# A change to a kernel

A Trainium2 kernel in raw Bass. Each change is traced through the code before it is run; then its result is given, and at the end why.

## The inputs

From the reference program:

~~~python
kernel_name = 'mk_gnn_preln_d4_gnn_r16_e12ce8'
~~~

The reference program's inputs, by name, type and shape:

~~~text
x: float32 [3125, 48]
src: int32 [100000]
dst: int32 [100000]
edge_attr_40: float32 [100000, 40]
edge_weight: float32 [100000]
edge_weight1: float32 [100000, 1]
node_type_119: int32 [3125]
node_vec: float32 [3125]
L0_gnn_Wq: float32 [4, 48, 48]
L0_gnn_gq: float32 [4, 48]
L0_gnn_bq: float32 [4, 48]
L0_gnn_Wk: float32 [4, 48, 48]
L0_gnn_gk: float32 [4, 48]
L0_gnn_bk: float32 [4, 48]
L0_gnn_Wm: float32 [4, 48, 48]
L0_gnn_Wu: float32 [4, 96, 48]
L0_gnn_go: float32 [4, 48]
L0_gnn_bo: float32 [4, 48]
L0_gnn_F1W: float32 [40, 48]
L0_gnn_F1b: float32 [48]
L0_gnn_F2W: float32 [48, 48]
L0_gnn_F2b: float32 [48]
L0_gnn_gn: float32 [48]
L0_gnn_bn: float32 [48]
L0_gnn_emb: float32 [119, 32]
L0_gnn_adapt: float32 [32, 32]
L3_gnn_timestep: float32 [1]
L3_gnn_Wtm: float32 [128, 128]
L3_gnn_btm: float32 [128]
L3_gnn_W_in: float32 [48, 144]
L3_gnn_b_in: float32 [144]
L3_gnn_g_in: float32 [144]
L3_gnn_be_in: float32 [144]
L3_gnn_Wt1: float32 [128, 432]
L3_gnn_bt1: float32 [432]
L3_gnn_Wc1: float32 [144, 432]
L3_gnn_bc1: float32 [432]
L3_gnn_g1: float32 [432]
L3_gnn_be1: float32 [432]
L3_gnn_Wt2: float32 [128, 144]
L3_gnn_bt2: float32 [144]
L3_gnn_Wc2: float32 [432, 144]
L3_gnn_bc2: float32 [144]
L3_gnn_g2: float32 [144]
L3_gnn_be2: float32 [144]
L3_gnn_W_out: float32 [144, 48]
L3_gnn_b_out: float32 [48]
L3_gnn_g_out: float32 [48]
L3_gnn_be_out: float32 [48]
~~~

## The kernel

This version passes the check below. Parts that the changes do not touch are left out, as marked.

~~~python
import math
from contextlib import ExitStack, contextmanager
import numpy as np
import concourse.bass as bass
from concourse import mybir
from concourse.alu_op_type import AluOpType as ALU
ACT = mybir.ActivationFunctionType
F32 = mybir.dt.float32
BF16 = mybir.dt.bfloat16
F8 = mybir.dt.float8e4
I32 = mybir.dt.int32
I16 = mybir.dt.int16
U32 = mybir.dt.uint32
AX = mybir.AxisListType.X
P = 128
N, E, H, RBF, LAYERS, G = 3125, 100000, 48, 40, 4, 32
NB = -(-N // P)
NP = NB * P
# ... lines 19 to 25 left out
KT = NW + 1
# ... lines 27 to 39 left out
H1 = H + 1
GT = H1 + G
# ... lines 42 to 108 left out
def bucket(nc, c, ps, m, a, w, given, list1, list2, wins, ncold, feats, nodes, embp, z, adapt, mult, logm, table0,
# ... lines 110 to 153 left out
    tab0 = m.sb("bk_tab0", [P, NB, GT])
    tab0p = m.sb("bk_tab0p", [P, NB, 3, GT], BF16)
# ... lines 156 to 159 left out
    rest = match[:].rearrange("p r e -> p (r e)").bitcast(F32)[:, 0:NB * GT].rearrange("p (b f) -> p b f", f=GT)
# ... lines 161 to 167 left out
    with stage(nc, "bucket", *names, *[f"attr{k}" for k in range(4)], *[f"landed{k}" for k in range(RG)],
# ... lines 169 to 344 left out
        def _(act):
# ... lines 346 to 369 left out
            def named(q):
                bs = by_four[q]
                act.wait_ge(s_adapted, q + 1)
                act.copy(tab0[:, bs[0]:bs[-1] + 1, H1:GT],
# ... lines 374 to 571 left out
def spill_again(nc, c, ps, m, list1, wins, mask1, mask2, trips, ncold, spill_dst, spill_at, got, pos):
# ... lines 573 to 585 left out
    with stage(nc, "spill_again", "got", "iota", "step", "hot", "sums", "over", "colds") as (
            block, s_got, s_iota, s_step, s_hot, s_sums, s_over, s_colds):
        @block.sync
        def _(sp):
            sp.dma_start(got[:], list1[0:HOT, :].rearrange("(i p k) w -> p i k w", p=P, k=KT)[:, :, NW, R_CW:REC]
# ... lines 591 to 608 left out
        def _(dve):
# ... lines 610 to 615 left out
            link(dve.tensor_tensor(ge[:], bc(got[:, :, 3], KT), along(wins, NB), ALU.is_ge))
            link(dve.tensor_reduce(win[:], ge[:], AX, ALU.add))
            link(dve.tensor_scalar(valid[:], got[:, :, 3], 0.0, None, ALU.is_ge))
            dve.tensor_tensor(hot[:], ge[:, :, 0:NW], ge[:, :, 1:KT], ALU.subtract).then_inc(s_hot, 1)
            link(dve.tensor_copy(spill_at, got[:, :, 2:4]))
            link(dve.tensor_scalar(place[:], got[:, :, 3], 0.0, None, ALU.max))
# ... lines 622 to 665 left out
def node_rows(nc, c, ps, a, layer, h, logm, vec, wqk, wm, wmT, wub, wu, queryp, table, queries, acc, nmax, near, ahead, m):
# ... lines 667 to 681 left out
    both = m.sb("nr_both", [P, NB, W])
# ... lines 683 to 697 left out
    with stage(nc, "node_rows", "w", "vec", "wu", "link", "centred", "scaled", "cols", "turned", "hT", "qk", "got", "sq", "var",
               "std", "both", "rest", "parts", "upper", "wm", "wmT", "wmu", "wu2", "out", "near", "ahead",
               *[f"table{i}" for i in range(NC)]) as (
# ... lines 701 to 703 left out
        def _(sp):
# ... lines 705 to 715 left out
            def write(i):
# ... lines 717 to 720 left out
                for bs, to in homes(s):
                    sp.dma_start(rows(table, bs), to.rearrange("p b i f -> p b (i f)")).then_inc(s_table[i], 16)
                sp.dma_start(rows(queries, s), queryp[:, s].rearrange("p b i f -> p b (i f)")).then_inc(s_out, 16)
            def windows(i):
                for j in range(i + 1):
                    sp.wait_ge(s_table[j], 16 * len(homes(CS[j])))
                for k in FINE_OF[i]:
                    sp.dma_start(near[:, k].rearrange("p i f -> p (i f)"), table[WIN[k]:WIN[k] + P, :]).then_inc(s_near, 16)
# ... lines 729 to 743 left out
        def _(pool):
# ... lines 745 to 748 left out
            pool.memset(acc, 0.0)
# ... lines 750 to 786 left out
        def _(act):
# ... lines 788 to 791 left out
            def got(i):
# ... lines 793 to 812 left out
            for i in range(NC + 2):
                if i < NC:
# ... lines 815 to 818 left out
                    got(i)
# ... lines 820 to 865 left out
                if i:
                    norm(i - 1)
                    parts(i - 1)
def gate_edges(nc, c, ps, m, list1, lists, table0, spill_dst, starts, embp, acc, w1, dead, second, choice):
    list2, spilt, place2, w2 = second
    sel, off, tops, base, wbase = choice
    EARLY, BACK = 12, 8
    TAKE = [range(0, 6), range(6, 12), range(12, 18), range(18, 23), range(23, 28), range(28, 33), range(33, 38)]
    Q = len(TAKE)
    U = Q * NB
    CHUNK = [(0, 8), (8, 20), (20, 32), (32, KT)]
    MAKE = [(side, a, b if side == "s" else min(b, NW)) for a, b in CHUNK for side in ("d", "s")]
    NM = len(MAKE)
    MAKE_AT = [range(NM * q // Q, NM * (q + 1) // Q) for q in range(Q)]
    TURN = [(n, side, range(k, min(k + 4, b))) for n, (side, a, b) in enumerate(MAKE) for k in range(a, b, 4)]
# ... lines 881 to 887 stand in the diff
    W4 = P // 4
    loc, byte = m.sb("gt_loc", [P, 2, KT], I32), m.sb("gt_byte", [P, 2, KT], I32)
    quarter, word = m.sb("gt_quarter", [P, 2, 2, KT], BF16), m.sb("gt_word", [P, 2, 2, KT], I32)
    count = m.sb("gt_count", [P, W4], BF16)
    same = m.sb("gt_same", [P, 2, 12, W4], BF16)
    hot_s, hot_d = m.sb("gt_hot_s", [P, HB, KT, P], F8), m.sb("gt_hot_d", [P, HB, NW, P], F8)
    hotT_s, hotT_d = m.sb("gt_hotT_s", [P, 2, KT, P], F8), m.sb("gt_hotT_d", [P, 2, NW, P], F8)
    emb = m.sb("gt_emb", [P, 2, 6, G])
    prod = m.sb("gt_prod", [P, 2, 6, G])
    dots = m.sb("gt_dots", [P, 2, 6])
    gate = m.sb("gt_gate", [P, 2, 6, H1])
    msg = m.sb("gt_msg", [P, 4, 6, 3, H1])
    names = ["near", "at", "hot", "turned", "copied", "rows", "emb", "prod", "msg", "rest", "split2", "sum", "added",
             "link", "second", "back", "same", "dots", "gate"]
    with stage(nc, "gate", *names, *[f"rec{k}" for k in range(HB)], *[f"outh{k}" for k in range(HB)], "outt0", "outt1",
               "outa0", "outa1", "outa2", *[f"far{k}" for k in range(4)]) as (
            block, s_near, s_at, s_hot, s_turned, s_copied, s_rows, s_emb, s_prod, s_msg, s_rest, s_split2, s_sum,
            s_added, s_link, s_second, s_back, s_same, s_dots, s_gate, *dmas):
        s_rec, s_outh, s_outt, s_outa, s_far = dmas[0:3], dmas[3:6], dmas[6:8], dmas[8:11], dmas[11:15]
        @block.sync
        def _(sp):
            def load(i):
                if i >= HB:
                    sp.wait_ge(s_msg, Q * (i - HB + 1))
                    sp.wait_ge(s_emb, Q * (i - HB + 1))
                    sp.wait_ge(s_at, 4 * (i - HB + 1))
                    sp.wait_ge(s_outa[i % HB], 16 * (i // HB))
                sp.dma_start(rec[:, i % HB].rearrange("p k w -> p (k w)"),
                             list1[P * KT * i:P * KT * (i + 1), :].rearrange("(p k) w -> p (k w)", k=KT)
                             ).then_inc(s_rec[i % HB], 16)
# ... lines 918 to 922 left out
            for i in range(NB):
                flat = lambda v, n: v[:, n].rearrange("p k e -> p (k e)")
                sp.wait_ge(s_rec[i % HB], 16 * (i // HB + 1))
                sp.dma_start(lists["attr"][i].rearrange("p (k f) -> p k f", f=RBF), rec[:, i % HB, :, 0:RBF]
                             ).then_inc(s_outa[i % HB], 16)
                sp.wait_ge(s_hot, NM * (i + 1))
                sp.dma_start(lists["hot_s"][i], flat(hot_s, i % HB)).then_inc(s_outh[i % HB], 16)
                sp.dma_start(lists["hot_d"][i], flat(hot_d, i % HB)).then_inc(s_outh[i % HB], 16)
# ... lines 931 to 933 left out
                if i + HB < NB:
                    load(i + HB)
# ... lines 936 to 938 left out
            for n in range(HB):
                times = (NB - 1 - n) // HB + 1
# ... lines 941 to 946 left out
        def _(pool):
# ... lines 948 to 952 left out
            def remainders(u):
                n, x = len(TAKE[u % Q]), msg[:, u % 4]
                pool.wait_ge(s_msg, u + 1)
                pool.tensor_tensor(x[:, 0:n, 1, :], x[:, 0:n, 0, :], high(x[:, 0:n, 0, :]), ALU.subtract).then_inc(s_rest, 1)
                pool.wait_ge(s_rest, u + 1)
                pool.tensor_tensor(x[:, 0:n, 2, :], x[:, 0:n, 1, :], high(x[:, 0:n, 1, :]), ALU.subtract).then_inc(s_split2, 1)
            def gates(u):
                i, q = divmod(u, Q)
                n, a, b = len(TAKE[q]), TAKE[q][0], TAKE[q][-1] + 1
                pool.wait_ge(s_dots, u + 1)
                pool.tensor_tensor(gate[:, u % 2, 0:n, 0:H], rec[:, i % HB, a:b, R_GATE:R_GATE + H],
                                   bc(dots[:, u % 2, 0:n], H), ALU.add).then_inc(s_gate, 1)
            def store(i):
                pool.indirect_dma_start(list2, bass.IndirectOffsetOnAxis(place2[:, i:i + 1], 0), spilt[:, i, 1:],
                                        None).then_inc(s_second, 16)
            fetch(0)
            pool.iota(base[:], [[P, 32]], base=0, channel_multiplier=0, allow_small_or_imprecise_dtypes=True)
# ... lines 970 to 978 stand in the diff
                    fetch(u // Q + 1)
            remainders(U - 1)
        @block.tensor
        def _(pe):
            def turn_hot(i, x):
                n, side, ks = TURN[x]
                y = NT * i + x
                pe.wait_ge(s_hot, NM * i + n + 1)
                if y >= 2:
                    pe.wait_ge(s_copied, y - 1)
                hot = hot_s if side == "s" else hot_d
                for j, k in enumerate(ks):
                    ins = pe.matmul(ps[:, y % 2, P * j:P * j + P], hot[:, i % HB, k, :], c["identb"][:], start=True, stop=True)
                ins.then_inc(s_turned, 1)
            def rows(i, q, turns):
                u = Q * i + q
                turns = list(turns)
# ... lines 996 to 1003 stand in the diff
                        turn_hot(*turns.pop(0))
                    if k == NW:
                        pe.wait_ge(s_far[i % 4], 16 * (i // 4 + 1))
# ... lines 1007 to 1013 stand in the diff
                ins.then_inc(s_rows, 1)
            def total(i, q):
                u = Q * i + q
                pe.wait_ge(s_split2, u + 1)
# ... lines 1018 to 1024 stand in the diff
                for x in TURN_OF[q]:
                    turn_hot(0, x)
            pe.wait_ge(s_near, 16 * NW)
            for u in range(U + 3):
                i, q = divmod(u, Q)
                turns = []
                if q and i + 1 < NB:
                    turns = [(i + 1, x) for x in TURN_OF[q - 1]]
                elif not q and 0 < i < NB:
                    for x in TURN_OF[Q - 1]:
                        turn_hot(i, x)
                if u < U:
                    rows(i, q, turns)
                if u >= 3:
                    total(*divmod(u - 3, Q))
        @block.scalar
        def _(act):
# ... lines 1042 to 1051 left out
            def emb_in(u):
# ... lines 1053 to 1056 left out
                for j, k in enumerate(TAKE[q]):
                    ins = act.mul(emb[:, u % 2, j, :], ps[:, 4 + u % 2, G * j:G * j + G], rec[:, i % HB, k, R_CW:R_CW + 1])
# ... lines 1059 to 1062 left out
            for u in range(U):
# ... lines 1064 to 1072 left out
        def _(dve):
            link = Link(dve, s_link)
            def at_nodes(i):
                at = i % 2
                dve.wait_ge(s_rec[i % HB], 16 * (i // HB + 1))
                if i >= 2:
                    dve.wait_ge(s_hot, NM * (i - 1))
                dve.tensor_scalar(loc[:, 0, :], rec[:, i % HB, :, R_SRC], -float(P * i), None, ALU.add).then_inc(s_at, 1)
                dve.tensor_tensor(loc[:, 1, :], rec[:, i % HB, :, R_DST], starts, ALU.subtract).then_inc(s_at, 1)
                dve.tensor_scalar(dead[:, i, :], rec[:, i % HB, :, R_SRC], 0.0, -BIG, ALU.is_lt, ALU.mult).then_inc(s_at, 1)
                dve.wait_ge(s_at, 4 * i + 3)
                dve.tensor_tensor(w1[:, i, :], rec[:, i % HB, :, R_W1], dead[:, i, :], ALU.add).then_inc(s_at, 1)
# ... lines 1085 to 1090 left out
                    side, a, b = MAKE[n]
                    m, v = NM * i + n, "sd".index(side)
                    if m >= 2:
                        dve.wait_ge(s_hot, m - 1)
                    dve.tensor_tensor(same[:, m % 2, 0:b - a, :], along(count[:], b - a),
                                      bc(quarter[:, i % 2, v, a:b], W4), ALU.is_equal).then_inc(s_same, 1)
            def one_hots(i, ns):
                for n in ns:
                    side, a, b = MAKE[n]
                    m, v = NM * i + n, "sd".index(side)
                    if n == 0 and i >= HB:
                        dve.wait_ge(s_outh[i % HB], 32 * (i // HB))
                        dve.wait_ge(s_sum, Q * (i - HB + 1))
                    dve.wait_ge(s_same, m + 1)
                    to = (hot_s if side == "s" else hot_d)[:, i % HB, a:b, :].bitcast(I32)
                    dve.tensor_tensor(to, same[:, m % 2, 0:b - a, :], bc(word[:, i % 2, v, a:b].bitcast(F32), W4), ALU.mult
# ... lines 1107 to 1113 stand in the diff
                dve.wait_ge(s_prod, u + 1)
# ... lines 1115 to 1121 stand in the diff
                dve.tensor_tensor(msg[:, u % 4, 0:n, 0, :], got[:, :, 0:H1], gate[:, u % 2, 0:n, :], ALU.mult
# ... lines 1123 to 1129 stand in the diff
            link(dve.tensor_copy(sel[:], bc(tops[0:3 * KT], P)))
            link(dve.tensor_scalar(off[:], c["ident"][:], 1.0, BIG, ALU.subtract, ALU.mult))
            link(dve.memset(wbase[:], 2.0 ** 20))
            link(dve.tensor_copy(wbase[:, 0:KT], starts))
            link(dve.memset(acc[:], 0.0))
            link(dve.memset(gate[:], 1.0))
            link(dve.tensor_copy(count[:], c["iota"][:, 0:W4]))
            at_nodes(0)
            dve.wait_ge(s_at, 4)
            for n in range(0, NM, 2):
                same_quarter(0, range(n, n + 2))
# ... lines 1141 to 1148 stand in the diff
                            at_nodes(i + 1)
# ... lines 1150 to 1155 stand in the diff
K1, KH = H1, 2 * H1
HT = 5
def attend(nc, c, ps, m, lists, table, near, hotT_s, hotT_d, queryp, dead, sel, acc, nmax, spill_dst, cold):
    ready, cold_list, cold_mask, queries = cold
    COLD_AT = 4, 6, 8
    TAKE = [range(0, 10), range(10, 20), range(20, 29), range(29, KT)]
    Q = len(TAKE)
    U = Q * NB
    RG = [range(k, min(k + 4, KT)) for k in range(0, KT, 4)]
    NR = len(RG)
    R_AT = [(8, NR), (0, 3), (3, 6), (6, 8)]
    LAG = 2 * Q + 2
    TOPS = [NR * i + R_AT[q][1] for i in range(NB) for q in (1, 2, 3, 0)]
    VB = 4
    far = m.sb("at_far", [P, 4, 3, KH], BF16)
    attr = m.sb("at_attr", [P, 2, KT, RBF])
    hot_s = m.sb("at_hot_s", [P, 2, KT, P], F8)
    key = m.sb("at_key", [P, 2, 10, H1])
# ... lines 1174 to 1188 left out
    with stage(nc, "attend", *names, *rings) as (
            block, s_keys, s_rowk, s_key, s_dot, s_score, s_split, s_turned, s_rows, s_laid, s_top, s_max, s_mgot, s_shift,
            s_prob, s_h, s_val, s_rest, s_split2, s_sum, s_added, s_link, s_minus, s_others, s_cold, s_coldi, s_coldr, *dmas):
        s_attr, s_hots, s_hotT, s_far = dmas[0:2], dmas[2:4], dmas[4:4 + HT], dmas[4 + HT:8 + HT]
        @block.sync
        def _(sp):
# ... lines 1195 to 1211 left out
            def last(i, h):
                if h == 0 and i >= 2:
                    sp.wait_ge(s_sum, Q * (i - 1))
                sp.dma_start(*half(hot_s[:, i % 2], lists["hot_s"][i], P, h)).then_inc(s_hots[i % 2], 16)
            def in_step(u, h):
                v = u - LAG - 3 + h
                if h == 0 and u < U:
# ... lines 1219 to 1235 left out
        def _(pool):
            def fetch(i):
                if i >= 4:
                    pool.wait_ge(s_h, Q * (i - 3))
                pool.indirect_dma_start(far[:, i % 4].rearrange("p i f -> p (i f)"), None, table,
                                        bass.IndirectOffsetOnAxis(spill_dst[:, i:i + 1], 0)).then_inc(s_far[i % 4], 16)
            def fetch_cold():
                idx = ready["idx"]
                pool.wait_ge(s_coldi, 2)
                pool.indirect_dma_start(ready["got"][:].rearrange("p n f -> p (n f)"), None, table,
# ... lines 1246 to 1264 left out
            for u in range(U + LAG + 2):
                i, q = divmod(u, Q)
                if 0 <= u - LAG - 2 < U:
                    remainders(u - LAG - 2)
                if u < U:
# ... lines 1270 to 1276 left out
        def _(pe):
# ... lines 1278 to 1281 left out
            def keys(i, q):
# ... lines 1283 to 1289 left out
                for j, k in enumerate(TAKE[q]):
                    if k == NW:
                        pe.wait_ge(s_far[i % 4], 16 * (i // 4 + 1))
                    for n in range(3):
                        where, what = place(i, k, n, 0)
                        pe.matmul(ps[:, 0, H1 * j:H1 * j + H1], where, what, start=(n == 0), stop=(n == 2))
# ... lines 1296 to 1322 left out
            def values(i, q):
# ... lines 1324 to 1326 left out
                for j, k in enumerate(TAKE[q]):
                    for n in range(3):
                        where, what = place(i, k, n, H1)
                        ins = pe.matmul(ps[:, 5, H1 * j:H1 * j + H1], where, what, start=(n == 0), stop=(n == 2))
                ins.then_inc(s_h, 1)
            def total(i, q):
                v = Q * i + q
                pe.wait_ge(s_split2, v + 1)
                if q == 0:
                    pe.wait_ge(s_hots[i % 2], 32 * (i // 2 + 1))
                    if i:
                        pe.wait_ge(s_added, i)
                for j, k in enumerate(TAKE[q]):
                    ins = pe.matmul(ps[:, 6, 0:3 * H1], hot_s[:, i % 2, k, :], high(val[:, v % VB, j].rearrange("p n f -> p (n f)")),
                                    start=(k == 0), stop=(k == KT - 1))
                ins.then_inc(s_sum, 1)
            for u in range(U + LAG + 3):
# ... lines 1344 to 1354 left out
                if 0 <= u - LAG < U:
# ... lines 1356 to 1363 left out
        def _(act):
# ... lines 1365 to 1400 left out
            for u in range(U + LAG + 2):
# ... lines 1402 to 1404 left out
                if 0 <= u - LAG - 1 < U:
                    weigh(*divmod(u - LAG - 1, Q))
                if u < U:
# ... lines 1408 to 1414 left out
        def _(dve):
# ... lines 1416 to 1469 left out
            def add(i):
                dve.wait_ge(s_sum, Q * (i + 1))
                dve.tensor_reduce(acc[:, i, :], ps[:, 6, 0:3 * H1].rearrange("p (n f) -> p f n", f=H1), AX, ALU.add
                                  ).then_inc(s_added, 1)
            dve.memset(minus_big[:], -BIG).then_inc(s_minus, 1)
            for u in range(U + LAG + 4):
# ... lines 1476 to 1478 left out
                if 1 <= u <= U:
# ... lines 1480 to 1494 left out
def cold_gate(nc, c, ps, m, list1, table0, embs, mask, trips, base, acc, w2, starts, lists, w1_2):
# ... lines 1496 to 1504 left out
    got, emb = m.sb("cg_got", [P, 3, GT], BF16), m.sb("cg_emb", [P, 3, G], BF16)
    row, erow = m.sb("cg_row", [P, GT]), m.sb("cg_erow", [P, G])
    prod, dot = m.sb("cg_prod", [P, G]), m.sb("cg_dot", [P, 1])
    msg, hot = m.sb("cg_msg", [P, H1]), m.sb("cg_hot", [P, P])
    with stage(nc, "cold_gate", "rec", "idx", "rows", "step", "hot", "sum", "passed", "made2", "turned2",
# ... lines 1510 to 1523 left out
        def _(pool):
            with pool.Fori(0, trips_of(pool, trips, 0)) as i:
                pool.wait_ge(s_idx, i + 1)
                pool.sem_inc(s_passed, 1)
                pool.indirect_dma_start(got[:].rearrange("p n f -> p (n f)"), None, table0,
# ... lines 1529 to 1550 left out
        def _(dve):
# ... lines 1552 to 1557 left out
            with dve.Fori(0, trips_of(dve, trips, 0)) as i:
# ... lines 1559 to 1571 left out
                link(dve.tensor_tensor(row[:], got[:, 0, :], got[:, 1, :], ALU.add))
                link(dve.tensor_tensor(row[:], row[:], got[:, 2, :], ALU.add))
                link(dve.tensor_tensor(erow[:], emb[:, 0, :], emb[:, 1, :], ALU.add))
                link(dve.tensor_tensor(erow[:], erow[:], emb[:, 2, :], ALU.add))
                link(dve.tensor_tensor(prod[:], row[:, H1:GT], erow[:], ALU.mult))
# ... lines 1577 to 1583 left out
                a = acc[:, bass.ds(b, 1), :].rearrange("p o f -> p (o f)")
                dve.tensor_tensor(a, a, ps[:, 0, 0:H1], ALU.add).then_inc(s_step, 1)
def cold_rows(m, width):
    return {"rec": m.sb("cold_rec", [P, width]), "none": m.sb("cold_none", [P, 1]), "idx": m.sb("cold_idx", [P, 2], U32),
            "got": m.sb("cold_got", [P, 3, KH], BF16), "other": m.sb("cold_other", [P, 3, H1], BF16)}
def cold_update(nc, c, ps, m, ready, rows, table, dots, mask, trips, base, acc, nmax, h, tmp, recip, vec, wu):
    bits, PER, FREE = 5, 16, 4
    rec, none, idx, got, other = (ready[k] for k in ("rec", "none", "idx", "got", "other"))
# ... lines 1592 to 1600 left out
    both = m.sb("nu_both", [P, NB, K])
    xT = m.sb("nu_xT", [K, NP])
    mean, var = m.sb("nu_mean", [P, NB]), m.sb("nu_var", [P, NB])
    with stage(nc, "cold_update", "rec", "idx", "rows", "step", "out", "laid", "max", "prob", "turned", "copied", "sum", "acc", "passed", "ready",
               "link", "gap", "kept", "msg", "flipped", "xT", "up", "leak", "left", "mid", "sq", "var", "std") as (
            block, s_rec, s_idx, s_rows, s_step, s_out, s_laid, s_max, s_prob, s_turned, s_copied, s_sum, s_acc, s_passed, s_ready,
            s_link, s_gap, s_kept, s_msg, s_flipped, s_xT, s_up, s_leak, s_left, s_mid, s_sq, s_var, s_std):
# ... lines 1608 to 1615 left out
        def _(pool):
            pool.memset(both[:, :, H:64], 0.0).then_inc(s_gap, 1)
            with pool.Fori(0, trips_of(pool, trips, 0)) as i:
                pool.wait_ge(s_idx, i + 1)
                pool.sem_inc(s_passed, 1)
                pool.indirect_dma_start(got[:].rearrange("p n f -> p (n f)"), None, table,
# ... lines 1622 to 1627 left out
        def _(pe):
# ... lines 1629 to 1635 left out
            def turned(g):
# ... lines 1637 to 1639 left out
                pe.wait_ge(s_msg, chunk + 1)
# ... lines 1641 to 1695 left out
        def _(dve):
            dve.sem_inc(s_ready, 1)
            with dve.Fori(0, trips_of(dve, trips, 0)) as i:
# ... lines 1699 to 1703 left out
                link(dve.tensor_tensor(row[:], got[:, 0, :], got[:, 1, :], ALU.add))
                link(dve.tensor_tensor(row[:], row[:], got[:, 2, :], ALU.add))
# ... lines 1706 to 1731 left out
                a = acc[:, bass.ds(b, 1), :].rearrange("p o f -> p (o f)")
# ... lines 1733 to 1758 left out
            link(dve.tensor_scalar(recip, acc[:, 0:NB, H], 1e-10, None, ALU.max))
            link(dve.reciprocal(recip, recip))
            for s in CS:
                dve.tensor_tensor(both[:, s, 64:K], acc[:, s, 0:H], bc(recip[:, s], H), ALU.mult).then_inc(s_msg, 1)
# ... lines 1763 to 1769 left out
def sum_rows(m, name, width):
    return {"rec": m.sb(f"{name}_rec", [P, width]), "none": m.sb(f"{name}_none", [P, 1]), "idx": m.sb(f"{name}_idx", [P, 1], U32),
            "got": m.sb(f"{name}_got", [P, 3, H1], BF16)}
class ColdSums:
    SEMS = ("rec", "idx", "rows", "step", "out", "laid", "max", "prob", "turned", "copied", "sum", "acc", "passed", "ready")
    PER, FREE, BITS = 11, 4, 6
    def __init__(self, c, ps, m, name, ready, rows, words, mask, trips, n_trips, base, acc, nmax, table, bank):
        self.c, self.ps, self.rows, self.words, self.mask, self.trips, self.n_trips = c, ps, rows, words, mask, trips, n_trips
        self.base, self.acc, self.nmax, self.table, self.bank = base, acc, nmax, table, bank
        self.rec, self.none, self.idx, self.got = (ready[k] for k in ("rec", "none", "idx", "got"))
# ... lines 1780 to 1794 left out
    def fetch(self, pool):
        with pool.Fori(0, self.count(pool)) as i:
            pool.wait_ge(self.s_idx, i + 1)
            pool.sem_inc(self.s_passed, 1)
            pool.indirect_dma_start(self.got[:].rearrange("p n f -> p (n f)"), None, self.table,
# ... lines 1800 to 1803 left out
        c, ps, k = self.c, self.ps, self.bank
# ... lines 1805 to 1816 left out
    def softmax(self, dve):
        c, ps, k, rec, none, got, row, out_of = self.c, self.ps, self.bank, self.rec, self.none, self.got, self.row, self.out_of
        w_from, w_to, w_score = self.words
        dve.sem_inc(self.s_ready, 1)
        with dve.Fori(0, self.count(dve)) as i:
# ... lines 1822 to 1826 left out
            link(dve.tensor_tensor(row[:], got[:, 0, :], got[:, 1, :], ALU.add))
            link(dve.tensor_tensor(row[:], row[:], got[:, 2, :], ALU.add))
# ... lines 1829 to 1849 left out
            a = self.acc[:, bass.ds(b, 1), :].rearrange("p o f -> p (o f)")
# ... lines 1851 to 1853 left out
def sum_edges(nc, c, ps, m, cold, acc, x, h, tmp, recip):
# ... lines 1855 to 1862 left out
    with stage(nc, "sum_edges", "wide", "done", "moved", "step", "low", "exp", *[f"{k}_{i}" for i in range(2) for k in ColdSums.SEMS]
# ... lines 1864 to 1878 left out
        def _(pe):
# ... lines 1880 to 1883 left out
            for g, bs in enumerate(groups):
                for j, b in enumerate(bs):
                    ks = touch(b)
                    for k in ks:
                        w, at = WEND[k] - WIN[k], P - (WIN[k] - P * b)
                        ins = pe.matmul(ps[:, 6 + g, H1 * j:H1 * j + H1], wide[0:w, at:at + P], acc[0:w, k, :], start=(k == ks[0]),
# ... lines 1890 to 1898 left out
        def _(dve):
# ... lines 1900 to 1904 left out
            link(dve.tensor_scalar(recip[:, rest], acc[:, FINE:NW, H], 1e-30, None, ALU.max))
# ... lines 1906 to 1909 left out
            dve.tensor_tensor(h[:, rest, :], acc[:, FINE:NW, 0:H], bc(recip[:, rest], H), ALU.mult)
# ... lines 1911 to 1917 left out
def weigh_edges(nc, c, ps, m, lists, table, w1, w1_2, sel, off, nmax, prob, spill_src, far, hotT_next, hot_next,
# ... lines 1919 to 1921 left out
    J = NB + 1
# ... lines 1923 to 1935 left out
    with stage(nc, "weigh", "split", "turned", "rows", "laid", "top", "max", "got", "shift", "prob", "link",
               "clear", "far", "next", "table", *[f"in{k}" for k in range(R)]) as (
# ... lines 1938 to 1955 left out
        def _(pool):
            pool.wait_ge(s_table, 16)
            for k in range(NW):
                pool.indirect_dma_start(far[:, k].rearrange("p n f -> p (n f)"), None, table,
# ... lines 1960 to 1996 left out
        def _(act):
            act.dma_start(table.rearrange("(b p) w -> p b w", p=P), hp[:].rearrange("p b i f -> p b (i f)")).then_inc(s_table, 16)
# ... lines 1999 to 2043 left out
def gather_sums(nc, c, ps, m, lists, far, hotT, hot, hp, prob, acc, table, cold):
    TAKE = [range(0, 10), range(10, 20), range(20, 29), range(29, NW)]
    Q = len(TAKE)
    J = NB + 1
    U = Q * J
    PB = 10
    VB = (0, 1, 6, 7)
    SL, SV, LAG = hot.shape[1], 6, 4
# ... lines 2052 to 2055 left out
    with stage(nc, "sums1", "zero", "h", "val0", "val1", "rest", "split2", "sum", "out", "crec", "cstep", "cidx", "crows", *[f"src{k}" for k in range(SL)],
# ... lines 2057 to 2075 left out
        def _(pool):
            for v in range(U):
                n, x = len(TAKE[v % Q]), val[:, v % SV]
                if v == CROWS:
                    pool.wait_ge(s_cidx, 2)
                    for one, _, _, _ in cold:
                        pool.indirect_dma_start(one["got"][:].rearrange("p n f -> p (n f)"), None, table,
# ... lines 2083 to 2087 left out
        def _(pe):
            def values(j, q):
# ... lines 2090 to 2094 left out
                for x, k in enumerate(TAKE[q]):
                    for n in range(3):
                        where, what = ((hotT[:, j % SL, k, :], hp[:, j, n, :]) if j < NB else (c["identb"][:], far[:, k, n, :]))
                        ins = pe.matmul(ps[:, VB[v % 4], H1 * x:H1 * x + H1], where, what, start=(n == 0), stop=(n == 2))
# ... lines 2099 to 2113 left out
            for u in range(U + LAG):
                if u < U:
# ... lines 2116 to 2119 left out
        def _(act):
            for v in range(1, U, 2):
# ... lines 2122 to 2129 left out
        def _(dve):
# ... lines 2131 to 2152 left out
            for v in range(U + 2):
                if v == CIDX:
                    cold_tiles()
                if v < U and v % 2 == 0:
# ... lines 2157 to 2159 left out
            dve.wait_ge(s_sum, U)
            for g in range(-(-NW // PB)):
                n = min(PB, NW - PB * g)
                dve.tensor_copy(acc[:, PB * g:PB * g + n, :],
# ... lines 2164 to 2173 left out
def rows_of_edges(sp, lists, ring, s_in, s_used):
    for x in range(NP3 * NB):
# ... lines 2176 to 2178 left out
        sp.dma_start(ring[:, x % 4, 0:P * (b - a)], lists["hot_s"][i][:, P * a:P * b]).then_inc(s_in[x % 4], 16)
# ... lines 2180 to 2189 left out
def count_edges(nc, c, m, ps, lists, spill_at, C, spare, top):
    ACT_BANKS = 4
    DVE_BANKS = len(BANKS) - ACT_BANKS
    SL, HELD = 3, 23
# ... lines 2194 to 2205 left out
    with stage(nc, "count", "iota", "none", "made", "spilt", "used", "copied", "copied_v", *[f"in{k}" for k in range(SL)]) as (
            block, s_iota, s_none, s_made, s_spilt, s_used, s_copied, s_copied_v, *s_in):
        @block.sync
        def _(sp):
            for i in range(NB):
                if AFTER[i] is not None:
                    sp.wait_ge(s_used, NW * (AFTER[i] + 1))
                for side, name in enumerate(("hot_s", "hot_d")):
# ... lines 2214 to 2407 left out
def first_nodes(nc, m, a, h, tmp, acc, recip, vec, wu):
    mean, var = m.sb("fn_mean", [P, NB]), m.sb("fn_var", [P, NB])
    with stage(nc, "first_nodes", "step", "rows", "var", "std", "gap") as (block, step, s_rows, s_var, s_std, s_gap):
# ... lines 2411 to 2423 left out
        def _(dve):
            link = Link(dve, step)
            link(dve.tensor_scalar(recip[:], acc[:, 0:NB, H], 1e-8, None, ALU.max))
            link(dve.reciprocal(recip[:], recip[:]))
            link(dve.tensor_tensor(tmp[:], acc[:, 0:NB, 0:H], bc(recip[:], H), ALU.mult))
# ... lines 2429 to 2441 left out
def first_part(nc, c, m, ps, a, x, h, tmp, table0, embs, embp, mult, logm, list1, lists, spill_dst, starts, mask, trips, base, w1,
               dead, sel, off, second, w1_2, choice):
    table = nc.dram_tensor("table", [NP, 3 * KH], BF16).ap()
    queries = nc.dram_tensor("queries", [NP, 3 * H1], BF16).ap()
    rows_of = lambda t: t.rearrange("(b p) w -> p b w", p=P)
    acc = m.sb("acc", [P, 32, H1])
# ... lines 2448 to 2450 left out
    with ExitStack() as ctx0:
        gate_edges(nc, c, ps, Memory(nc, ctx0), list1, lists, table0, spill_dst, starts, embp, acc, w1, dead, second, choice)
    with ExitStack() as ctx0:
        cold_gate(nc, c, ps, Memory(nc, ctx0), list1, table0, embs, mask, trips, base, acc, second[3], starts, lists, w1_2)
# ... lines 2455 to 2459 left out
    with ExitStack() as ctx0:
        first_nodes(nc, Memory(nc, ctx0), a, h, tmp, acc, recip, vec, wu)
    with nc.Fori(0, LAYERS) as layer:
        with ExitStack() as ctx0:
            ready = cold_rows(Memory(nc, ctx0), REC)
            with ExitStack() as ctx2:
# ... lines 2466 to 2470 left out
                with ExitStack() as ctx3:
                    node_rows(nc, c, ps, a, layer, h, logm[:], vec, wqk, wm, wmT, wub, wu, queryp, table, queries, acc[:], nmax[:],
                              near, first, Memory(nc, ctx3))
                attend(nc, c, ps, t, lists, table, near, hotT_s, hotT_d, queryp, dead, sel, acc, nmax, spill_dst,
                       (ready, list1[COLD:COLD + P, :], mask, queries))
            with ExitStack() as ctx2:
                cold_update(nc, c, ps, Memory(nc, ctx2), ready, list1[COLD:COLD + CAP + P, :], table, queries, mask, trips, base, acc,
                            nmax, h, tmp, recip[:], vec, wu)
def second_part(nc, c, ctx, ps, x, h, tmp, lists, list1, list2, w1, w1_2, w2, sel, off, wbase, mask, mask2, trips):
    m = Memory(nc, ctx)
    table = nc.dram_tensor("table1", [NP, 3 * H1], BF16).ap()
    acc, nmax = m.sb("acc1", [P, 64, H1]), m.sb("nmax1", [P, 64])
# ... lines 2483 to 2487 left out
    with ExitStack() as ctx0:
# ... lines 2489 to 2493 left out
        with stage(nc, "rows1", "step", "var", "std", "clear", "one") as (block, step, s_var, s_std, s_clear, s_one):
            @block.gpsimd
            def _(pool):
                pool.memset(tab[:, :, H:H1], 1.0).then_inc(s_one, 1)
                pool.memset(acc[:], 0.0).then_inc(s_clear, 1)
# ... lines 2499 to 2522 left out
    with ExitStack() as ctx0:
# ... lines 2524 to 2526 left out
        with ExitStack() as ctx1:
            weigh_edges(nc, c, ps, Memory(nc, ctx1), lists, table, w1, w1_2, sel, off, nmax, prob[:], spill_src[:], far, hotT, hot,
                        hp)
        with ExitStack() as ctx1:
            gather_sums(nc, c, ps, Memory(nc, ctx1), lists, far, hotT, hot, hp, prob, acc, table,
                        [(ready[0], list1[COLD:COLD + P, :], (R_SRC, R_W1), mask), (ready[1], list2[COLD2:COLD2 + P, :], (1, 0), mask2)])
    with ExitStack() as ctx0:
        t = Memory(nc, ctx0)
        cold = [ColdSums(c, ps, t, "cs1", ready[0], list1[COLD:COLD + CAP + P, :], (R_SRC, R_DST, R_W1), mask, trips, 1, wbase, acc,
                         nmax, table, 0),
                ColdSums(c, ps, t, "cs2", ready[1], list2[COLD2:COLD2 + CAP2 + P, :], (1, 2, 0), mask2, trips, 3, wbase, acc, nmax,
                         table, 3)]
        sum_edges(nc, c, ps, t, cold, acc, x[:], h[:], tmp[:], recip[:])
def needed(eng, many):
    return eng.If(eng.value_load(many[0:1, 0:1], min_val=0, max_val=1) > 0)
class Left:
    RING = 5
# ... lines 2544 to 2555 left out
    def products(self, pe, out, rows, *sems, C=None):
        landed, s_pieces, s_added = sems[0:self.RING], *sems[self.RING:]
        pe.sem_inc(s_pieces, self.RING)
        pe.sem_inc(s_added, 1)
        with pe.Fori(0, NB) as d:
            pe.wait_ge(s_added, d + 1)
# ... lines 2562 to 2569 left out
def degrees(nc, c, m, ps, C, dinv, many, again, left, top, x, h, tmp, start):
# ... lines 2571 to 2610 left out
    with ExitStack() as ctx, stage(nc, "deg_left", *Left.SEMS) as (block, *sems):
        s_added = sems[-1]
# ... lines 2613 to 2622 left out
        def _(dve):
            with needed(dve, many):
                with dve.Fori(0, NB) as d:
                    dve.wait_ge(sems[Left.RING], d * NB + (NB + Left.RING))
                    o = dinv[:, bass.ds(d, 1)]
                    dve.tensor_scalar(o, ps[:, 5, 0:1], 1.0, None, ALU.add).then_inc(s_added, 1)
# ... lines 2629 to 2639 left out
    def __init__(self, c, ps, m, name, y, sq, rows, loads, relu_before=False, relu_after=False, eps=1e-5):
        self.c, self.ps, self.y, self.sq, self.rows, self.loads = c, ps, y, sq, rows, loads
# ... lines 2642 to 2686 left out
class Spread:
# ... lines 2688 to 2691 left out
        self.nc, self.c, self.ps, self.C, self.dinv, self.many, self.left = nc, c, ps, C, dinv, many, left
# ... lines 2693 to 2699 left out
    def run(self, name, g, out, start, norm, more):
        nc, ps, C, parts, scaled, dinv = self.nc, self.ps, self.C, self.parts, self.scaled, self.dinv
# ... lines 2702 to 2705 left out
        with stage(nc, name, "scaled", "p0", "rest", "p1", "split", "summed", "added", "step", "more", "extra", *Norm.SEMS,
                   *Left.SEMS) as (
                block, s_scaled, s_p0, s_rest, s_p1, s_split, s_summed, s_added, s_step, s_more, s_extra, *sems):
# ... lines 2709 to 2724 left out
            def _(dve):
# ... lines 2726 to 2757 left out
                for n, bs in enumerate(ENDS):
                    for d in bs:
                        dve.wait_ge(s_summed, d + 1)
                        dve.tensor_reduce(out[:, d, :], ps[:, d % AHEAD, 0:3 * H].rearrange("p (k f) -> p f k", f=H), AX, ALU.add
                                          ).then_inc(s_added, 1)
                    dve.wait_ge(s_added, bs[-1] + 1)
# ... lines 2764 to 2778 left out
            def _(pe):
# ... lines 2780 to 2791 left out
                for d in range(AHEAD, NB):
                    if norm is not None and d in norm.SUM_AT:
                        norm.total(pe, norm.SUM_AT.index(d))
                    pe.wait_ge(s_added, d - AHEAD + 1)
# ... lines 2796 to 2808 left out
def steps(nc, m, ps, C, dinv, many, left, h, spare, start, count):
# ... lines 2810 to 2818 left out
    with stage(nc, "steps", "scaled", "rest", "upper", "last", "summed", "added", "step", "more",
               *[f"{k}_{t}" for t in range(count) for k in Left.SEMS]) as (
            block, s_scaled, s_rest, s_upper, s_last, s_summed, s_added, s_step, s_more, *sems):
# ... lines 2822 to 2834 left out
        def _(dve):
# ... lines 2836 to 2857 left out
            def end(t, n):
                bs = GROUPS[n]
                for d in bs:
                    y = NB * t + d
                    dve.wait_ge(s_summed, y + 1)
                    dve.tensor_reduce(h[:, d, :], ps[:, y % AHEAD, 0:3 * H].rearrange("p (k f) -> p f k", f=H), AX, ALU.add
                                      ).then_inc(s_added, 1)
                dve.wait_ge(s_added, NB * t + bs[-1] + 1)
# ... lines 2866 to 2880 left out
        def _(pe):
# ... lines 2882 to 2889 left out
            for t in range(count):
                for d in range(AHEAD):
                    if t:
                        pe.wait_ge(s_added, NB * t + d - AHEAD + 1)
# ... lines 2894 to 2907 left out
                for d in range(AHEAD, NB):
                    pe.wait_ge(s_added, NB * t + d - AHEAD + 1)
# ... lines 2910 to 2922 left out
def batch_norm(nc, c, ps, name, y, sq, gain, bias, before, relu_before=False, relu_after=False, eps=1e-5):
# ... lines 2924 to 2970 left out
def wide_layer(nc, c, m, ps, y, memory, z, wide, spare, eps=1e-5):
    PER, J = 2, C9 // MC
# ... lines 2973 to 2982 left out
    with stage(nc, "wide_layer", "w0", "w1", "turned", "copied", "mixed", "relu", "step", "mean", "squared", "var", "root", "fold",
               "summed", "added", "rows", "taken", "ones") as (
            block, s_w0, s_w1, s_turned, s_copied, s_mixed, s_relu, s_step, s_mean, s_squared, s_var, s_root, s_fold, s_summed,
            s_added, s_rows, s_taken, s_ones):
        s_w = (s_w0, s_w1)
        @block.sync
        def _(sp):
            for j in range(1, J):
                if j >= 2:
                    sp.wait_ge(s_added, S_ * (j - 1))
# ... lines 2993 to 2995 left out
        def _(pe):
# ... lines 2997 to 3016 left out
            def sum_up(j):
# ... lines 3018 to 3021 left out
                for q, bs in enumerate(sums):
                    x = S_ * j + q
                    if x >= 2:
                        pe.wait_ge(s_added, x - 1)
# ... lines 3026 to 3040 left out
        def _(act):
# ... lines 3042 to 3072 left out
            for j in range(J):
# ... lines 3074 to 3078 left out
                if j:
                    act.wait_ge(s_added, S_ * j)
# ... lines 3081 to 3085 left out
        def _(dve):
            link = Link(dve, s_step)
            dve.memset(ones, 1.0).then_inc(s_ones, 1)
            for j in range(J):
# ... lines 3090 to 3104 left out
                for q, bs in enumerate(sums):
# ... lines 3106 to 3108 left out
                    if j == 0:
                        dve.tensor_copy(o, p).then_inc(s_added, 1)
                    else:
                        dve.tensor_tensor(o if j + 1 < J else y[:, bs[0]:bs[-1] + 1, :], o, p, ALU.add).then_inc(s_added, 1)
# ... lines 3113 to 3207 left out
def last_nodes(nc, m, ps, a, te, x, h, tmp, kept, w_in):
# ... lines 3209 to 3220 left out
    with stage(nc, "last_nodes", "step", "angles", "weights", "w_in", "added", "kept", "var", "std", "turn", "sin", "mixed", "relu", "rows",
               "time", "te") as (block, step, s_angles, s_weights, s_w_in, s_added, s_kept, s_var, s_std, s_turn, s_sin, s_mixed,
                                 s_relu, s_rows, s_time, s_te):
        @block.sync
        def _(sp):
# ... lines 3226 to 3230 left out
            sp.wait_ge(s_added, 1)
# ... lines 3232 to 3252 left out
        def _(dve):
            link = Link(dve, step)
            dve.tensor_tensor(x[:], x[:], h[:], ALU.add).then_inc(s_added, 1)
            dve.wait_ge(s_added, 1)
# ... lines 3257 to 3284 left out
def network(nc, m, ps, a, o):
# ... lines 3286 to 3288 left out
    lists = {"hot_s": nc.dram_tensor("rows_src", [NB, P, KT * P], F8).ap(),
             "hotT_s": nc.dram_tensor("rows_src_t", [NB, P, KT * P], F8).ap(),
             "hot_d": nc.dram_tensor("rows_dst", [NB + 1, P, NW * P], F8).ap(),
             "hotT_d": nc.dram_tensor("rows_dst_t", [NB + 1, P, NW * P], F8).ap(),
             "attr": nc.dram_tensor("attr", [NB, P, KT * RBF], F32).ap()}
    table0 = nc.dram_tensor("table0", [NP, 3 * GT], BF16).ap()
# ... lines 3295 to 3398 left out
        network(nc, Memory(nc, ctx), ctx.enter_context(nc.psum_tensor("banks", [P, 8, 512], F32)), a, o)
# ... lines 3400 to 3402 left out
~~~

## The check

Each version is built for the chip and then run in the instruction-level simulator with its race detector on. The run must end, and the outputs must be finite and agree with the reference within bounds. A version can fail by a data race, a semaphore race, a deadlock, NaN or inf, wrong values, a read of memory that it has not written, or a refusal by the build. The simulator fills memory that was never written with NaN and refuses most reads of bytes that still belong to an earlier tile.

## Change 1, to the kernel above

~~~diff
--- before.py
+++ after.py
@@ -881,7 +881,7 @@
     NT = len(TURN)
     TURN_OF = [[x for x, (n, _, _) in enumerate(TURN) if n in MAKE_AT[q]] for q in range(Q)]
     NEEDS = [1 + max(x for x, (_, _, ks) in enumerate(TURN) if any(k in ks for k in take)) for take in TAKE]
-    HB = 3
+    HB, GOT = 3, (2, 3, 7)
     near = m.sb("gt_near", [P, NW, 3, GT], BF16)
     far = m.sb("gt_far", [P, 4, 3, GT], BF16)
     rec = m.sb("gt_rec", [P, HB, KT, REC])
@@ -970,9 +970,9 @@
             for i in range(EARLY):
                 store(i)
             for u in range(U):
+                gates(u)
                 if u:
                     remainders(u - 1)
-                gates(u)
                 if EARLY + u < NB:
                     store(EARLY + u)
                 if u % Q == 0 and u // Q + 1 < NB:
@@ -996,8 +996,9 @@
                 if turns:
                     turn_hot(*turns.pop(0))
                 pe.wait_ge(s_copied, NT * i + NEEDS[q])
+                if u >= 3:
+                    pe.wait_ge(s_msg, u - 2)
                 if u >= 2:
-                    pe.wait_ge(s_msg, u - 1)
                     pe.wait_ge(s_emb, u - 1)
                 for j, k in enumerate(TAKE[q]):
                     if j and j % 2 == 0 and turns:
@@ -1007,7 +1008,7 @@
                     for n in range(3):
                         where, table = ((hotT_d[:, i % 2, k, :], near[:, k, n, :]) if k < NW else
                                         (c["identb"][:], far[:, i % 4, n, :]))
-                        pe.matmul(ps[:, 2 + u % 2, GT * j:GT * j + GT], where, table, start=(n == 0), stop=(n == 2))
+                        pe.matmul(ps[:, GOT[u % 3], GT * j:GT * j + GT], where, table, start=(n == 0), stop=(n == 2))
                     for n in range(3):
                         ins = pe.matmul(ps[:, 4 + u % 2, G * j:G * j + G], hotT_s[:, i % 2, k, :],
                                         embp[:, i, G * n:G * n + G], start=(n == 0), stop=(n == 2))
@@ -1018,7 +1019,7 @@
                 if q == 0 and i >= 2:
                     pe.wait_ge(s_added, i - 1)
                 for j, k in enumerate(TAKE[q]):
-                    ins = pe.matmul(ps[:, 6 + i % 2, 0:3 * H1], hot_s[:, i % HB, k, :],
+                    ins = pe.matmul(ps[:, 6, 3 * H1 * (i % 2):3 * H1 * (i % 2) + 3 * H1], hot_s[:, i % HB, k, :],
                                     high(msg[:, u % 4, j].rearrange("p n f -> p (n f)")), start=(k == 0), stop=(k == KT - 1))
                 ins.then_inc(s_sum, 1)
             for q in range(Q):
@@ -1107,7 +1108,7 @@
                                       ).then_inc(s_hot, 1)
             def dot_products(u):
                 n = len(TAKE[u % Q])
-                got = ps[:, 2 + u % 2, 0:GT * n].rearrange("p (j f) -> p j f", f=GT)
+                got = ps[:, GOT[u % 3], 0:GT * n].rearrange("p (j f) -> p j f", f=GT)
                 dve.wait_ge(s_emb, u + 1)
                 dve.tensor_tensor(prod[:, u % 2, 0:n, :], got[:, :, H1:GT], emb[:, u % 2, 0:n, :], ALU.mult
                                   ).then_inc(s_prod, 1)
@@ -1115,7 +1116,7 @@
                 dve.tensor_reduce(dots[:, u % 2, 0:n], prod[:, u % 2, 0:n, :], AX, ALU.add).then_inc(s_dots, 1)
             def message(u):
                 n = len(TAKE[u % Q])
-                got = ps[:, 2 + u % 2, 0:GT * n].rearrange("p (j f) -> p j f", f=GT)
+                got = ps[:, GOT[u % 3], 0:GT * n].rearrange("p (j f) -> p j f", f=GT)
                 dve.wait_ge(s_gate, u + 1)
                 if u >= 4:
                     dve.wait_ge(s_sum, u - 3)
@@ -1123,7 +1124,7 @@
                                   ).then_inc(s_msg, 1)
             def add(i):
                 dve.wait_ge(s_sum, Q * (i + 1))
-                dve.tensor_reduce(acc[:, i, :], ps[:, 6 + i % 2, 0:3 * H1].rearrange("p (n f) -> p f n", f=H1), AX, ALU.add
+                dve.tensor_reduce(acc[:, i, :], ps[:, 6, 3 * H1 * (i % 2):3 * H1 * (i % 2) + 3 * H1].rearrange("p (n f) -> p f n", f=H1), AX, ALU.add
                                   ).then_inc(s_added, 1)
             link(dve.tensor_tensor(tops[:], c["ident"][:, 0:KT], c["ident"][:, KT:2 * KT], ALU.add))
             link(dve.tensor_tensor(tops[:], tops[:], c["ident"][:, 2 * KT:3 * KT], ALU.add))
@@ -1141,8 +1142,6 @@
                 one_hots(0, range(n, n + 2))
             for u in range(U + 4):
                 i, q = divmod(u, Q)
-                if 1 <= u <= U:
-                    message(u - 1)
                 if u < U:
                     if i + 1 < NB:
                         if q == 0:
@@ -1150,6 +1149,9 @@
                             dve.wait_ge(s_at, 4 * (i + 2))
                         same_quarter(i + 1, MAKE_AT[q])
                         one_hots(i + 1, MAKE_AT[q])
+                if 1 <= u <= U:
+                    message(u - 1)
+                if u < U:
                     dot_products(u)
                 if u >= Q + 3 and (u - 3) % Q == 0:
                     add((u - 3) // Q - 1)
~~~

### Trace

1. The diff, hunk by hunk.
 - `HB, GOT = 3, (2, 3, 7)`: adds a tuple of PSUM banks and leaves HB as it was.
 - Pool loop: `gates(u)` moves ahead of `remainders(u - 1)`. Touches gate, dots, rec, msg, s_dots, s_gate, s_msg, s_rest, s_split2.
 - PE `rows`: the s_msg wait becomes `u - 2` from u = 3. The s_emb wait stays `u - 1` from u = 2.
 - `rows` output: bank `2 + u % 2` becomes `GOT[u % 3]`.
 - PE `total` output: banks 6 and 7 become bank 6 alone, at columns 0..146 or 147..293.
 - `dot_products` and `message`: they read `GOT[u % 3]`.
 - `add`: it reads the matching half of bank 6.
 - DVE loop: `message(u - 1)` moves behind the one-hot work, still ahead of `dot_products(u)`.

2. Is the three-bank ring of `rows` safe? u = 0, 1, 2, 3 use banks 2, 3, 7, 2. `rows` at u = 3 waits `s_msg, 1`, so message(0) has read bank 2. For dot_products(0), message(0) waits `s_gate, 1`; that gate waited `s_dots, 1`, and the reduce behind it waited `s_prod, 1`. Both readers are therefore done. A middle trip u = 50 uses bank GOT[2] = 7 and waits s_msg 48, which is message(47), and 47 % 3 = 2. The last trip u = U-1 waits s_msg U-3, which is message(U-4), in the same residue. The emb banks 4 and 5 keep period 2 and s_emb `u - 1`, so emb_in(u-2) is done. Width: 6 * GT = 6 * 81 = 486 columns, inside 512. The ring holds.

3. Does the Pool swap let `gates(u)` overwrite a gate slot still being read? Slot u % 2 was last read by message(u-2). In Pool order, trip u-1 ran `remainders(u - 2)`, whose first line is `pool.wait_ge(s_msg, u - 1)` once its argument is put in, so message(u-2) had completed. For u = 0 and 1 the only earlier write is `link(dve.memset(gate[:], 1.0))`, ahead of the first dots on DVE. After the loop `remainders(U - 1)` still follows gates(U-1). This closes.

4. Do the swaps build a cycle? DVE trip u runs message(u-1), needing s_gate u from gates(u-1). That gate needs dots(u-1) from DVE trip u-1. `gates(u)` needs dots(u), which needs emb(u) and therefore rows(u). PE has by then passed total(u-4), which needs s_split2 u-3 from remainders(u-4), issued in Pool trip u-3. Message(u-1) waits s_sum `u - 4`, that is total(u-5), at PE trip u-2. Every dependency points backwards. The waits inside `emb_in` and `fetch` are left out.

5. Does the later message starve the one-hots at a tile's start? At u = Q*i with Q = 7, one_hots(i+1, [0]) waits `s_sum >= Q * (i - 1)`. Take i = 3: s_sum 14, total(13), which needs message(13). DVE at trip 21 has already issued message(19). at_nodes(4) needs the load of record tile 4, whose sync wait on s_msg is for Q * (4 - 3 + 1) = 14. Also past. MAKE_AT over NM = 8 gives sizes 1,1,1,1,1,1,2, so two `same` slots serve. `dve.wait_ge(s_hot, m - 1)` for m = 7 of a tile waits for six of that tile's one-hots, already issued. No stall arises.

6. Do prod and dots lose their order by the new placement? Message(u-1), with its wait s_gate u, still stands ahead of dot_products(u). That gate had waited for dots(u-1), so the reads of the slots used at u-2 are over as well. The wait stays in place.

7. Two accumulation groups in bank 6: does the second `start` spoil the first? total(i, 0) with k = 0 clears the written bits of the whole bank in the written quadrants, not the data (the Trainium skill, PSUM page). All of group i's matmuls, up to total(i, 6), precede total(i+1, 0) in PE order, and matmuls complete in order. Group i takes no more additions, so its sums stay right. The columns 0..146 and 147..293 are disjoint, and 294 fits in 512. The values hold.

8. What orders `add(i)` on DVE against `total(i+1, ...)` on PE, now in the same bank? Take i = 2. `add(2)` is issued when (u-3)//7 - 1 = 2 with (u-3) % 7 = 0, so at u = 24. It waits `s_sum, Q * (i + 1)` = 21, which is total(20). It reads bank 6, columns 0..146. Tile 3's totals are v = 21..27. total(21) waits `s_split2, 22` and, since q = 0 and i = 3, `pe.wait_ge(s_added, i - 1)` = 2, which means add(0) and add(1) only. It writes bank 6, columns 147..293.

9. Could another chain order them? total(21) stands in PE trip 24, behind rows(24). rows(24) waits s_msg 22, which is message(21), from DVE trip 22, before add(2). remainders(21) likewise needs only message(21). So nothing makes total(21) wait for add(2). In the other direction, add(2) follows dot_products(24), which needs emb(24) and rows(24); rows(24) comes before total(21) on PE. So add(2) does not wait for total(21). After rows(24), PE runs total(21), then rows(25), which needs s_msg 23, already posted at DVE trip 23, then total(22), which needs message(22), also from trip 23. Those writes and add(2)'s read are unordered both ways.

10. Did the old layout have this pair? It had add(2) on bank 6 and total(21) on bank 7, with bank 6 next written by total(28) under `s_added >= 3`. The column ranges remain ordered by that wait, but the bank is now shared. The PSUM page says a TensorE write and a VectorE read of one bank and quadrant at once is a collision even at disjoint columns, and asks for semaphores by bank. Both accesses span all 128 partitions, so every quadrant is shared.

11. First and last occurrences. add(0) at u = 10 waits s_sum 7; total(7) at PE trip 10 has i = 1, so `if q == 0 and i >= 2` gives no s_added wait at all. The first unordered pair is already there, and it recurs at each tile boundary up to add(NB-2). add(NB-1) has no later total beside it.

12. Weighing. The bank ring, the Pool swap and the DVE swap close. The merged accumulator bank leaves add(i) and total(i+1, ...) unordered in bank 6 from the first tile on. The sums themselves stay right, so wrong values are not the expected sign, and no cycle was found. The actual overlap depends on timing, but no wait excludes it. The forecast is a PSUM bank conflict between the DVE reduce and the PE matmuls, reported as a race.

Verdict before the run: it fails with a data race (chance of passing: 13 in 100).

### Result

The version failed with a data race.

~~~text
PsumBankConflict: PSUM bank conflict (core 0): DVE READ(banks) and the earlier PE WRITE(banks) both use PSUM bank 6, partitions 0-31, and nothing orders them: the earlier instruction is PE instruction #4858 and engine DVE is only synchronized with PE instructions through #4852.
Prior Instruction I-17009 :  PE Matmult out=[dt.float32@banks_set+3219:[[4096, 128], [1, 147]]] in=[dt.bfloat16@sb_gt_msg_set+6763:[[7056, 128], [2, 147]], dt.float8e4@sb_gt_hot_s_set+5504:[[14592, 128], [1, 128]]] start_tensor_calc=False stop_tensor_calc=False tile_size=(128, 128) tile_position=(0, 0)  update:S[gate_sum]++1
Current Instruction I-29120 : DVE TensorReduce wait:S[gate_sum]>=7 out=[dt.float32@sb_acc_set:[[1568, 128], [1, 49]]] in=[dt.float32@banks_set+3072:[[4096, 128], [1, 49], [49, 3]]] op=AluOpType.add axis=AxisListType.X  update:S[gate_added]++1
~~~

## Trying a fix

Step 11 names this pair: the reduce waiting `gate_sum` >= 7 is `add(0)`, and #4858, writing 147 columns at 3219 = 3072 + 147 in bank 6, is the last matmul of `total(7)`, beyond the #4852 to which DVE is synchronized.

~~~diff
--- before.py
+++ after.py
@@ -1017,6 +1017,6 @@
                 u = Q * i + q
                 pe.wait_ge(s_split2, u + 1)
-                if q == 0 and i >= 2:
-                    pe.wait_ge(s_added, i - 1)
+                if q == 0 and i:
+                    pe.wait_ge(s_added, i)
                 for j, k in enumerate(TAKE[q]):
                     ins = pe.matmul(ps[:, 6, 3 * H1 * (i % 2):3 * H1 * (i % 2) + 3 * H1], hot_s[:, i % HB, k, :],
~~~

`total(i, 0)` now waits until `add(i - 1)` has read bank 6, so no write of tile i meets that read. The risk is a cycle: at trip 10 `add(0)` needs total(6) and rows(10), both ahead of total(7) on PE, and every later boundary repeats this. The bank ring and swaps stay. Unprinted waits on the scalar and Pool engines leave a small doubt. Chance of passing: 92 in 100.

The patched version passed the check.

The run confirms that the tightened `s_added` wait ends the bank 6 conflict and completes in the simulator; the patched version was not run on a chip. It cures the fault. It gives up the overlap of `add(i - 1)` with `total(i, 0)`, so the two column halves no longer let those two run together. The ring and the swaps stay, though no run tested either alone.

## Why change 1 failed

The deciding rule is on the Trainium skill's PSUM page: engines must be ordered by bank and quadrant, not by address, so disjoint columns are no protection. Before the change, `ps[:, 6 + i % 2, ...]` put consecutive tiles in different banks, and that split protected the pair; the old guard was written for two banks.

A chip can be harmed too: the page measures a TensorE write with a VectorE read in one bank and quadrant as PSUM_COLLISION, mostly with wrong read data, when the accesses overlap.

The trace in hindsight. Steps 8 to 11 decided it. A statement in step 9 is false. It says "remainders(21) likewise needs only message(21)": in the Pool loop `gates(22)` stands ahead of `remainders(21)` and waits `s_dots` 23, and `remainders` also waits `s_rest` 22. The `s_dots` count comes from DVE trip 22, and the `s_rest` count from Pool's own first subtract in `remainders(21)`; neither needs `add(2)` in trip 24, so the conclusion stands. The no-cycle finding of step 4 rested partly on left-out waits. The patched version keeps the bank ring and both swaps, with only the `s_added` wait tightened, and completes, which supports steps 2 to 7 in the simulator. The trace named no second fault.

To carry over. When a change packs accumulators from two PSUM banks into disjoint columns of one, recheck every wait between two engines that use it as if the bank were one buffer in each quadrant that they share, starting with the first trip that the old guard skipped.
